# Image tokens, cosine attention, then attention over a product-key memory

A Trainium2 kernel in raw Bass, and a series of changes to it. Each change is traced through the code, then its result is given.

The kernel takes 64 images in passes of `NB = 8`, so a pass holds `T = 520` tokens of 65 per image. In each pass `front` builds the tokens, a layer norm, cosine attention and a second layer norm, while the work of the eight heads scores tokens against product keys, keeps the 16 best sums, weights table rows into `kv` and attends over the result. The tensor queue fills PSUM banks such as `FR` and `TK`, the scalar and vector queues empty and transform them, gpsimd does elementwise work in SBUF, and the sync queue stores the output. The tensor, scalar, vector and gpsimd queues walk the same numbered slots, and semaphores order one queue against another. At the end of a pass gpsimd waits on `pass_end`, clears the pass semaphores that it has not cleared earlier and raises `pass_clear`.

## The inputs

The reference program's inputs, by name, type and shape:

~~~text
x: float32 [64, 1, 112, 112]
cls_tok: float32 [1, 1, 64]
L0_tok_W: float32 [7, 64]
L0_tok_b: float32 [64]
L0_attn_qkv_w: float32 [192, 64]
L0_attn_qkv_b: float32 [192]
L0_attn_proj_w: float32 [64, 64]
L0_attn_proj_b: float32 [64]
L0_attn_logit_scale: float32 [8]
L0_attn_mlp1_w: float32 [96, 2]
L0_attn_mlp1_b: float32 [96]
L0_attn_mlp2_w: float32 [8, 96]
L0_attn_mlp2_b: float32 [8]
L0_ffn_Wq_pk: float32 [64, 512]
L0_ffn_pk_keys: float32 [2, 64, 8, 32]
L0_ffn_Wq: float32 [64, 512]
L0_ffn_keys_table: float32 [32768, 64]
L0_ffn_values_table: float32 [32768, 64]
L0_ffn_Wo: float32 [512, 64]
~~~

## The kernel

This version passes the check below. Parts that the changes do not touch are left out, as marked.

~~~python
from contextlib import ExitStack
import numpy as np
import concourse.bass as bass
from concourse import mybir
F32 = mybir.dt.float32
F32R = mybir.dt.float32r
ALU = mybir.AluOpType
ACT = mybir.ActivationFunctionType
AX = mybir.AxisListType
B, IMG, C = 64, 112, 64
GRID = 8
L = GRID * GRID + 1
H, HD = 8, 8
META = 96
NK, DK, TOPK = 64, 32, 16
NB = 8
T = NB * L
ITERS = B // NB
HALF = T // 2
TT, NT = T // 5, 5
CH = NK * NK // 128
UNITS = 2 * CH
SLOTS = UNITS // 2
RING = 6
R0 = 4
R1 = 3
NCAND = R0 * TOPK + (TOPK - R0) * R1
LOWEST = -3.0e38
MASKED = -1.0e30
EXP_CAP = 80.0
ROUNDING = 2.0 ** -20
EPS = 1e-5
SCALE2 = float(C) ** -0.5
ROWS = 24
MAPS, TOK, LN1, QK, VAL, NRM, ATT = ROWS + 2, ROWS + 4, ROWS + 6, ROWS + 16, ROWS + 20, ROWS + 22, ROWS + 30
TASKS, PERIOD = 2 * NB, 6
PROJ = ATT + TASKS * PERIOD + 11
LN2 = PROJ + 4
def shape_constants():
    def resize(n):
        scale = n / GRID
        x = (np.arange(GRID) + 0.5) * scale - 0.5
        w = np.maximum(0.0, 1.0 - np.abs(x[:, None] - np.arange(n)[None, :]) / scale)
        return w / w.sum(axis=1, keepdims=True)
    def haar(n):
        lo, hi = np.zeros((n // 2, n)), np.zeros((n // 2, n))
        i = np.arange(n // 2)
        lo[i, 2 * i] = lo[i, 2 * i + 1] = hi[i, 2 * i] = 0.7071067811865476
        hi[i, 2 * i + 1] = -0.7071067811865476
        return lo, hi
# ... lines 51 to 71 left out
def build(nc, d):
    with ExitStack() as ctx:
        def sb(name, shape, dt=F32):
            return ctx.enter_context(nc.sbuf_tensor(name, shape, dt))
        pass_sems = []
        def bsem(name):
            s = ctx.enter_context(nc.semaphore(name))
            pass_sems.append(s)
            return s
# ... lines 81 to 115 left out
        def sem(name):
            return ctx.enter_context(nc.semaphore(name))
        consts_in, spread_in = sem("consts_in"), sem("spread_in")
        tables_in = [sem(f"table{h}_in") for h in range(H)]
        set_mm, set_act, set_dve, set_pool = sem("set_mm"), sem("set_act"), sem("set_dve"), sem("set_pool")
        pass_end, pass_clear = sem("pass_end"), sem("pass_clear")
        table = sb("table", [128, H, CH, 128])
        spread = sb("spread", [128, CH * 128], F32R)
        spread_f = table[:, H - 1, :, :].rearrange("p c n -> p (c n)")
        ident = sb("ident", [128, 128])
        filters = sb("filters", [IMG, 32])
        w_tok = sb("w_tok", [128, GRID, C])
# ... lines 128 to 130 left out
        w_v, center = v_center[0:C, :], v_center[C:128, :]
        head_of = sb("head_of", [128, 2 * H])
        w_qk, b_qk = sb("w_qk", [C, 128]), sb("b_qk", [128, 1])
        b_v, w_proj = sb("b_v", [L, C]), sb("w_proj", [C, C])
        q_scale = sb("q_scale", [C, 1])
        mlp2 = sb("mlp2", [META + 1, H])
        pos_bias = sb("pos_bias", [L, H, L])
        causal = sb("causal", [L, L])
        pk_q, pk_k = (table[0:DK, H - 2, 0:8, :].rearrange("p c n -> p (c n)").rearrange("p (g n) -> p g n", g=16),
                      table[0:DK, H - 2, 8:16, :].rearrange("p c n -> p (c n)").rearrange("p (g n) -> p g n", g=16))
        w_sim = sb("w_sim", [C, H, 2 * NK])
        w_q2, w_o2 = sb("w_q2", [C, H * C]), sb("w_o2", [C, H, C])
        eps, mean = sb("eps", [128, 1]), sb("mean", [C, 1])
        h_sb, xh = sb("h_sb", [C, T]), sb("xh", [C, T])
        wts = sb("wts", [128, RING, HALF])
        kv = sb("kv", [128, T])
        rz_row = sb("rz_row", [128, 2, T])
        st_hi, st_lo = sb("st_hi", [128, 2, T], F32R), sb("st_lo", [128, 2, T], F32R)
        q2, s2, pt2 = sb("q2", [C, T]), sb("s2", [128, T]), sb("pt2", [L, T])
        o2, v2 = q2, s2[0:L, 0:NB * C].rearrange("p (b c) -> p b c", b=NB)
        y_sb = s2[0:TT, 0:NT * C]
        sc = sb("sc", [TT, 4, 2 * NK])
        best = sb("best", [TT, 2, 2, TOPK])
        rest = sb("rest", [TT, 2, NK])
        cand, cand_rest = sb("cand", [TT, NCAND]), sb("cand_rest", [TT, NCAND])
        top = sb("top", [TT, 4, 24])
        stat = sb("stat", [TT, 4, 4])
        cand_e = sb("cand_e", [TT, TOPK])
        red2 = sb("red2", [L, 2, NB])
        hx = sb("hx", [128, T])
# ... lines 161 to 166 left out
        sq = scratch_v[:, 0:T]
        inv = scratch_v[0:L, 0:NB * 128].rearrange("p (b c) -> p b c", b=NB)
        expo, pt = scratch[0:L, 0:2, :], scratch[0:L, 2:4, :]
        hid, rel, mlp1 = (wts[0:META + 1, 0, 0:2 * L - 1], wts[0:3, 1, 0:2 * L - 1],
# ... lines 171 to 179 left out
        ps = ctx.enter_context(nc.psum_tensor("ps", [128, 8, 512], F32))
        NA, FR, ACC, TK, AT = 3, 3, 4, 5, 6
        def pair(parts):
            return ps[0:parts, AT:AT + 2, 0:HALF]
        def halves(ap):
            return ap.rearrange("p (s t) -> p s t", s=2)
        def half(ap, s):
            return ap[:, s * HALF:(s + 1) * HALF]
# ... lines 188 to 196 left out
        def tile_at(u, step):
            t = (u - step) // 4
            return t if (u - step) % 4 == 0 and 0 <= t < NT else None
        def task_at(q, step):
            j = (q - ATT - step) // PERIOD
            return j if (q - ATT - step) % PERIOD == 0 and 0 <= j < TASKS else None
        def slots(kind):
            for hh in range(H + (kind == "last")):
                for u in range(SLOTS):
                    ahead = hh < H and (hh == H - 1 if kind == "first" else kind == "middle" or hh < H - 1)
                    yield (hh, u, hh * SLOTS + u, kind != "first" and hh < H, kind != "last", ahead,
                           kind != "first")
        def first_tile(kind, hh):
            return 0 if kind == "first" else NT * hh
        block = ctx.enter_context(nc.Block())
        @block.sync
        def _(sp):
# ... lines 214 to 230 left out
            with sp.Fori(0, ITERS - 1) as it:
# ... lines 232 to 237 left out
                sp.wait_ge(pass_clear, it + 2)
                sp.nop(nofuse=True)
            for k, block_id in enumerate([ITERS - 1, 0]):
                sp.wait_ge(y_out, k + 1)
                sp.dma_start(out_v[block_id, :, :, :], y_sb.rearrange("p (t c) -> p t c", t=NT))\
                    .then_inc(y_stored, 16)
                sp.wait_ge(y_stored, 16 * (k + 1))
        @block.gpsimd
        def _(pool):
            P = nc.gpsimd
            P.memset(eps[:, :], EPS).then_inc(set_pool, 1)
            P.memset(mean[:, :], 1.0 / C).then_inc(set_pool, 1)
            P.memset(kv[:, :], 0.0).then_inc(set_pool, 1)
            P.memset(q2[:, :], 0.0).then_inc(set_pool, 1)
            P.memset(h_sb[:, :], 0.0).then_inc(set_pool, 1)
            pool.wait_ge(set_pool, 5)
            pool.wait_ge(consts_in, 16 * len(consts))
            def front(q):
                for s in range(2):
                    if q == NRM + 3 + s:
                        pool.wait_ge(nrm_inv, 1)
                        P.tensor_copy(inv[:, 4 * s:4 * s + 4, :].rearrange("p b (h d) -> p b h d", d=HD),
                                      nrm[:, 4 * s:4 * s + 4, :].unsqueeze(3).to_broadcast([L, 4, 2 * H, HD]))\
                            .then_inc(nrm_spread, 1)
                j = task_at(q, -2)
                if j is not None:
                    b, s = j // 2, j % 2
                    pool.wait_ge(qk_unit, 4)
                    if j >= 2:
                        pool.wait_ge(s_mm, j - 1)
                    P.tensor_tensor(kx[:, j % 2, :, :],
                                    xf[:, b * L:(b + 1) * L].unsqueeze(1).to_broadcast([C, H // 2, L]),
                                    head_of[0:C, 4 * s:4 * s + 4].unsqueeze(2)
                                    .to_broadcast([C, H // 2, L]), ALU.mult).then_inc(kx_ready, 1)
                j = task_at(q, 3)
                if j is not None:
                    pool.wait_ge(s_red, j + 1)
                    e = expo[:, j % 2, :].rearrange("p (h m) -> p h m", h=H // 2)
                    P.tensor_tensor(e, e, red[:, j % 2, 0, :].unsqueeze(2).to_broadcast([L, H // 2, L]),
                                    ALU.subtract).then_inc(s_sub, 1)
            def candidates(n):
                pool.wait_ge(best_ready, 6 * (n + 1))
                if n >= 1:
                    pool.wait_ge(top_ready, 5 * (n - 1) + 2)
                b0, b1 = best[:, n % 2, 0, :], best[:, n % 2, 1, :]
                P.tensor_tensor(cand[:, 0:R0 * TOPK].rearrange("p (a b) -> p a b", a=R0),
                                b0[:, 0:R0].unsqueeze(2).to_broadcast([TT, R0, TOPK]),
                                b1.unsqueeze(1).to_broadcast([TT, R0, TOPK]), ALU.add)
                P.tensor_tensor(cand[:, R0 * TOPK:NCAND].rearrange("p (a b) -> p a b", b=R1),
                                b0[:, R0:TOPK].unsqueeze(2).to_broadcast([TT, TOPK - R0, R1]),
                                b1[:, 0:R1].unsqueeze(1).to_broadcast([TT, TOPK - R0, R1]), ALU.add)\
                    .then_inc(cand_ready, 1)
            def threshold(n):
                tp, st = top[:, n % 4, :], stat[:, n % 4, :]
                pool.wait_ge(top_ready, 5 * (n + 1))
                P.tensor_scalar(st[:, 1:2], tp[:, 15:16], tp[:, 16:17], -0.5, ALU.add, ALU.mult)
                P.tensor_scalar(st[:, 0:1], st[:, 0:1], ROUNDING, tp[:, 15:16], ALU.mult, ALU.subtract)\
                    .then_inc(pool_link, 1)
                pool.wait_ge(pool_link, 2 * n + 1)
                P.tensor_scalar(st[:, 0:1], st[:, 0:1], st[:, 1:2], tp[:, 0:1], ALU.min, ALU.add)\
                    .then_inc(pool_link, 1)
                pool.wait_ge(pool_link, 2 * n + 2)
                P.tensor_scalar(st[:, 1:2], st[:, 0:1], EXP_CAP, tp[:, 0:1], ALU.min, ALU.subtract)\
                    .then_inc(shift_ready, 1)
                pool.wait_ge(shift_ready, n + 1)
                P.tensor_scalar(sc[:, n % 4, 0:NK], sc[:, n % 4, 0:NK], st[:, 1:2], None, ALU.add)\
                    .then_inc(sc_shifted, 1)
            def attend(hh, u):
                s = s2[0:L, :].rearrange("p (b m) -> p b m", b=NB)
                if u == 5:
                    pool.wait_ge(s2_red, hh + 1)
                    P.tensor_tensor(s, s, red2[:, 0, :].unsqueeze(2).to_broadcast([L, NB, L]), ALU.subtract)\
                        .then_inc(s2_sub, 1)
                if u == 10:
                    pool.wait_ge(s2_inv, hh + 1)
                    P.tensor_tensor(s, s, red2[:, 1, :].unsqueeze(2).to_broadcast([L, NB, L]), ALU.mult)\
                        .then_inc(p2_ready, 1)
            def run(kind):
                for hh, u, q, dense, front_on, ahead, behind in slots(kind):
# ... lines 317 to 325 left out
                    if kind == "middle" and hh == H - 1 and u == 0:
                        pool.wait_ge(ln_ready, 4)
                        for s in front_sems:
                            pool.sem_clear(s)
                    if kind == "middle" and hh == H - 1 and u == 30:
                        pool.wait_ge(q2_out, H)
                        for s in attend_sems:
                            pool.sem_clear(s)
            def clear(kind):
                early = front_sems + attend_sems if kind == "middle" else []
                for s in pass_sems:
                    if s not in early:
                        pool.sem_clear(s)
                pool.nop().then_inc(pass_clear, 1)
            run("first")
            pool.wait_ge(pass_end, 4)
            pool.nop(nofuse=True)
            clear("first")
            with pool.Fori(0, ITERS - 1) as it:
                run("middle")
                pool.wait_ge(pass_end, it * 4 + 8)
                pool.nop(nofuse=True)
                clear("middle")
            run("last")
        @block.tensor
        def _(pe):
            mm = nc.tensor.matmul
            tr = nc.tensor.transpose
            pe.wait_ge(consts_in, 16 * len(consts))
            mm(ps[0:META, 0, 0:2 * L - 1], mlp1, rel, start=True, stop=True).then_inc(set_mm, 1)
            for g in range(2 * H):
                last = mm(ps[0:C, 2 + g // 8, (g % 8) * NK:(g % 8 + 1) * NK], pk_q[:, g, :], pk_k[:, g, :],
                          start=True, stop=True)
            last.then_inc(set_mm, 1)
            pe.wait_ge(set_act, 1)
            pe.wait_ge(set_dve, 1)
            for m in range(L):
                last = mm(ps[0:L, 4 + m // NK, (m % NK) * H:(m % NK + 1) * H], hid[:, L - 1 - m:2 * L - 1 - m],
                          mlp2[:, :], start=True, stop=True)
            last.then_inc(set_mm, 1)
            pe.wait_ge(set_act, 4)
            pe.wait_ge(set_pool, 5)
            def layernorm(q, n, start):
                for s in range(2):
                    if q == start + 2 * s:
                        if s == 1:
                            pe.wait_ge(cen_out, 2 * n + 1)
                        elif n == 0:
                            pe.wait_ge(h1_ready, 1)
                            pe.wait_ge(cls_set, 1)
                        else:
                            pe.wait_ge(h2_ready, 2)
                        mm(ps[0:C, FR, 0:HALF], center, half(hf, s), start=True, stop=True).then_inc(cen_mm, 1)
                    if q == start + 6 + 2 * s:
                        if s == 0:
                            pe.wait_ge(inv_ready, n + 1)
                        else:
                            pe.wait_ge(ln_ready, 2 * n + 1)
                        for b in range(4):
                            last = mm(ps[0:C, FR, b * L:(b + 1) * L],
                                      std[:, 4 * s + b:4 * s + b + 1].to_broadcast([L, C]), ident[0:L, 0:L],
                                      start=True, stop=True)
                        last.then_inc(inv_mm, 1)
                if q == start + 4:
                    pe.wait_ge(sq_ready, 2 * n + 2)
                    pe.wait_ge(cen_out, 2 * n + 2)
                    for b in range(NB):
                        last = mm(ps[0:L, FR, b:b + 1], sq[0:C, b * L:(b + 1) * L], mean[:, :],
                                  start=True, stop=True)
                    last.then_inc(var_mm, 1)
            def front(q):
                if q == ROWS:
                    pe.wait_ge(image_in, 16)
                    for b in range(NB):
                        last = mm(ps[0:IMG, FR, b * 32:(b + 1) * 32], image[:, b, :], filters[:, :],
                                  start=True, stop=True)
                    last.then_inc(rows_mm, 1)
                if q == MAPS:
                    pe.wait_ge(rows_out, 1)
                    rows_v = rows.rearrange("p (b r i) -> p b r i", b=NB, r=4)
                    for r in range(4):
                        last = mm(ps[32 * r:32 * r + 32, FR, 0:NB * GRID], filters[:, :], rows_v[:, :, r, :],
                                  start=True, stop=True)
                    last.then_inc(maps_mm, 1)
                if q == TOK:
# ... lines 411 to 415 left out
                for s in range(2):
                    if q == QK + 2 * s:
                        pe.wait_ge(ln_ready, 2)
                        if s == 1:
                            pe.wait_ge(qk_out, 1)
                        mm(ps[0:128, FR, 0:HALF], w_qk[:, :], half(xf, s), start=True, stop=True).then_inc(qk_mm, 1)
                if q == VAL:
                    pe.wait_ge(qk_out, 2)
                    for b in range(NB):
                        last = mm(ps[0:L, FR, b * C:(b + 1) * C], xf[:, b * L:(b + 1) * L], w_v,
                                  start=True, stop=True)
                    last.then_inc(v_mm, 1)
                if q == NRM:
                    pe.wait_ge(v_out, 1)
                    pe.wait_ge(qk_sq, 2)
                    for b in range(NB):
                        last = mm(ps[0:L, FR, b * 2 * H:(b + 1) * 2 * H], sq[:, b * L:(b + 1) * L], head_of[:, :],
                                  start=True, stop=True)
                    last.then_inc(nrm_mm, 1)
                for s in range(2):
                    if q == NRM + 4 + 2 * s:
                        pe.wait_ge(nrm_spread, s + 1)
                        if s == 1:
                            pe.wait_ge(qk_unit, 2)
                        for b in range(4):
                            last = mm(ps[0:128, FR, b * L:(b + 1) * L],
                                      inv[:, 4 * s + b, :],
                                      ident[0:L, 0:L], start=True, stop=True)
                        last.then_inc(nrm_turned, 1)
                j = task_at(q, 0)
                if j is not None:
                    b = j // 2
                    pe.wait_ge(kx_ready, j + 1)
                    if j == 1:
                        pe.wait_ge(s_add, 1)
                    if j >= 2:
                        pe.wait_ge(o_out, j - 1)
                    mm(ps[0:L, FR, 0:HALF], qk[0:C, b * L:(b + 1) * L], kx[:, j % 2, :, :]
                       .rearrange("p h m -> p (h m)"), start=True, stop=True).then_inc(s_mm, 1)
                j = task_at(q, 8)
                if j is not None:
# ... lines 457 to 461 left out
                    for h in range(4):
                        last = tr(ps[0:L, FR, h * L:(h + 1) * L], expo[:, j % 2, h * L:(h + 1) * L],
                                  ident[0:L, 0:L])
                    last.then_inc(pt_mm, 1)
                j = task_at(q, 15)
                if j is not None and j % 2 == 1:
                    pe.wait_ge(o_out, j + 1)
                    pe.wait_ge(pt_out, min(j + 2, TASKS))
                    tr(ps[0:C, FR, 0:L], o_tok[:, (j // 2) % 2, :], ident[0:L, 0:L]).then_inc(ot_mm, 1)
                j = task_at(q, 10)
                if j is not None:
# ... lines 473 to 480 left out
                for s in range(2):
                    if q == PROJ + 2 * s:
                        pe.wait_ge(ot_out, NB)
                        if s == 1:
                            pe.wait_ge(h2_ready, 1)
                        mm(ps[C:128, FR, 0:HALF], w_proj[:, :], half(xf, s), start=True, stop=True)\
                            .then_inc(proj_mm, 1)
                layernorm(q, 1, LN2)
            def scores(n, h, t):
                if n >= 1:
                    pe.wait_ge(sc_out, n)
                if n % NT >= 4 or n >= NT:
                    pe.wait_ge(st_ready, n - n % NT + max(0, n % NT - 3))
                if h == H:
                    pe.wait_ge(ln_ready, 4)
                src = xf if h == H else xh
                mm(ps[0:TT, TK, 0:128], src[:, t * TT:(t + 1) * TT], w_sim[:, h % H, :],
                   start=True, stop=True).then_inc(sc_mm, 1)
            def turn_scores(n):
                pe.wait_ge(sc_shifted, n + 1)
                pe.wait_ge(rz_ready, n + 1)
                pe.wait_ge(sc_out, n - n % NT + min(n % NT + 4, NT))
                if n >= 1:
                    pe.wait_ge(st_ready, n)
                tr(ps[0:128, TK, 128:128 + TT], sc[:, n % 4, :], ident[0:TT, 0:TT])
                mm(ps[0:128, TK, 256:256 + TT], stat[:, n % 4, 3:4].to_broadcast([TT, 128]), ident[0:TT, 0:TT],
                   start=True, stop=True).then_inc(st_mm, 1)
            def spread_scores(g):
                h, w = g // UNITS, g % UNITS
                s, c = w // CH, w % CH
                if w == 0 and h > 0:
                    pe.wait_ge(st_ready, NT * h)
                if g >= NA:
                    pe.wait_ge(w_ready, g - NA + 1)
                k = spread[:, c * 128:(c + 1) * 128]
                o = ps[0:128, g % NA, 0:HALF]
                mm(o, k, half(st_hi[:, h % 2, :], s), start=True, stop=False)
                mm(o, k, half(st_lo[:, h % 2, :], s), start=False, stop=True).then_inc(a_ready, 1)
            def add_rows(g):
                h, c = g // UNITS, g % CH
                pe.wait_ge(w_ready, g + 1)
                if g % UNITS == 0:
                    pe.wait_ge(tables_in[h], 16)
                if c == 0 and g > 0:
                    pe.wait_ge(kv_ready, g // CH)
                mm(ps[0:128, ACC, 0:HALF], table[:, h, c, :], wts[:, g % RING, :],
                   start=(c == 0), stop=(c == CH - 1)).then_inc(out_done, 1)
            def attend(hh, u):
# ... lines 529 to 603 left out
        def _(act):
            A = nc.scalar.activation
# ... lines 606 to 608 left out
            A(w_sim[:, :, :].rearrange("p h n -> p (h n)"),
              ps[0:C, 2:4, :].rearrange("p a n -> p (a n)"), ACT.Copy).then_inc(set_act, 1)
            act.wait_ge(set_mm, 3)
            A(pos_bias[:, :, 0:NK], ps[0:L, 4, :].rearrange("p (m h) -> p h m", h=H), ACT.Copy)\
                .then_inc(set_act, 1)
            A(pos_bias[:, :, NK:L], ps[0:L, 5, 0:H].rearrange("p (m h) -> p h m", h=H), ACT.Copy)\
                .then_inc(set_act, 1)
            act.wait_ge(set_dve, 3)
            A(q_scale[:, :], q_scale[:, :], ACT.Exp).then_inc(set_act, 1)
            act.wait_ge(set_pool, 1)
            def layernorm(q, n, start):
                for s in range(2):
                    if q == start + 2 * s:
                        act.wait_ge(cen_mm, 2 * n + s + 1)
                        A(half(sq[0:C, :], s), ps[0:C, FR, 0:HALF], ACT.Square).then_inc(sq_ready, 1)
                if q == start + 4:
                    act.wait_ge(var_mm, n + 1)
                    A(std[:, :], ps[0:L, FR, 0:NB], ACT.Sqrt, bias=eps[0:L, 0:1]).then_inc(std_ready, 1)
            def front(q):
                if q == ROWS:
                    act.wait_ge(rows_mm, 1)
                    A(rows, ps[0:IMG, FR, 0:NB * 32], ACT.Copy).then_inc(rows_out, 1)
                if q == MAPS:
                    act.wait_ge(maps_mm, 1)
                    A(maps, ps[0:128, FR, 0:NB * GRID], ACT.Copy).then_inc(maps_out, 1)
                if q == TOK:
                    act.wait_ge(tok_mm, 1)
                    act.wait_ge(cls_set, 1)
                if TOK <= q < TOK + 2:
                    h_tok = hf.rearrange("p (b n) -> p b n", b=NB)[:, :, 1:L]\
                        .rearrange("p b (i j) -> p j b i", j=GRID)
                    tok = ps[C:128, FR, :].rearrange("p (j b i) -> p j b i", j=GRID, b=NB)
                    for j in range(4 * (q - TOK), 4 * (q - TOK) + 4):
                        last = A(h_tok[:, j, :, :], tok[:, j, :, :], ACT.Identity, bias=tok_b)
                    if q == TOK + 1:
                        last.then_inc(h1_ready, 1)
                layernorm(q, 0, LN1)
                for s in range(2):
                    if q == QK + 2 * s:
                        act.wait_ge(qk_mm, s + 1)
                        A(half(qk[:, :], s), ps[0:128, FR, 0:HALF], ACT.Identity, bias=b_qk[:, 0:1])\
                            .then_inc(qk_out, 1)
                    if q == QK + 2 * s + 1:
                        act.wait_ge(qk_out, s + 1)
                        A(half(sq, s), half(qk[:, :], s), ACT.Square).then_inc(qk_sq, 1)
                if q == NRM:
                    act.wait_ge(nrm_mm, 1)
                    A(nrm.rearrange("p b h -> p (b h)"), ps[0:L, FR, 0:2 * C], ACT.Sqrt).then_inc(nrm_ready, 1)
                j = task_at(q, 4)
                if j is not None:
                    act.wait_ge(s_sub, j + 1)
                    A(expo[:, j % 2, :], expo[:, j % 2, :], ACT.Exp).then_inc(s_exp, 1)
                j = task_at(q, 8)
                if j is not None:
                    act.wait_ge(pt_mm, j + 1)
                    if j >= 2:
                        act.wait_ge(o_mm, j - 1)
                    A(pt[:, j % 2, :], ps[0:L, FR, 0:HALF], ACT.Copy).then_inc(pt_out, 1)
                j = task_at(q, 15)
                if j is not None and j % 2 == 1:
                    act.wait_ge(ot_mm, j // 2 + 1)
                    A(xf[:, (j // 2) * L:(j // 2 + 1) * L], ps[0:C, FR, 0:L], ACT.Copy).then_inc(ot_out, 1)
                layernorm(q, 1, LN2)
            def scores(n):
                act.wait_ge(sc_mm, n + 1)
                if n >= 4:
                    act.wait_ge(st_mm, n - 3)
                A(sc[:, n % 4, :], ps[0:TT, TK, 0:128], ACT.Copy).then_inc(sc_out, 1)
            def partition_sum(n):
                act.wait_ge(shift_ready, n + 1)
                A(cand_e[:, :], top[:, n % 4, 0:TOPK], ACT.Exp, bias=stat[:, n % 4, 1:2],
                  accum_out=stat[:, n % 4, 2:3]).then_inc(z_ready, 1)
            def turned_scores(n, h, t):
                act.wait_ge(st_mm, n + 1)
                if h >= 2 and t == 0:
                    act.wait_ge(kv_ready, 2 * h - 2)
                A(rz_row[:, h % 2, t * TT:(t + 1) * TT], ps[0:128, TK, 256:256 + TT], ACT.Copy)
                A(st_hi[:, h % 2, t * TT:(t + 1) * TT], ps[0:128, TK, 128:128 + TT], ACT.Copy)\
                    .then_inc(hi_ready, 1)
            def exp_unit(g):
                act.wait_ge(a_ready, g + 1)
                if g >= RING:
                    act.wait_ge(out_done, g - RING + 1)
                A(wts[:, g % RING, :], ps[0:128, g % NA, 0:HALF], ACT.Exp).then_inc(e_ready, 1)
            def attend(hh, u):
# ... lines 694 to 696 left out
                if u == 12:
                    act.wait_ge(pt2_mm, hh + 1)
                    A(halves(pt2[:, :]), pair(L), ACT.Copy).then_inc(pt2_out, 1)
                if u == 14:
                    act.wait_ge(v2_mm, hh + 1)
                    A(v2.rearrange("p b c -> p (b c)"), ps[0:L, AT, :], ACT.Copy).then_inc(v2_out, 1)
                if u == 16:
                    act.wait_ge(o2_mm, hh + 1)
                    A(halves(o2[:, :]), pair(C), ACT.Copy).then_inc(o2_out, 1)
                if u == 20 and hh % H == 0:
                    act.wait_ge(y_mm, hh // H + 1)
                    A(y_sb, ps[0:TT, AT, 0:NT * C], ACT.Copy).then_inc(y_out, 1)
                if u == 28 and hh < H:
                    act.wait_ge(q2_mm, hh + 1)
                    A(halves(q2[:, :]), pair(C), ACT.Copy, scale=SCALE2).then_inc(q2_out, 1)
            def run(kind):
                for hh, u, q, dense, front_on, ahead, behind in slots(kind):
# ... lines 714 to 736 left out
        def _(dve):
            V = nc.vector
# ... lines 739 to 742 left out
            V.tensor_scalar(q_scale[:, :], q_scale[:, :], float(np.log(1.0 / 0.01)), None, ALU.min)\
                .then_inc(set_dve, 1)
            dve.wait_ge(set_act, 5)
            def layernorm(q, n, start):
                for s in range(2):
                    if q == start + 2 * s + 1:
                        dve.wait_ge(sq_ready, 2 * n + s + 1)
                        V.tensor_copy(half(xf, s), ps[0:C, FR, 0:HALF]).then_inc(cen_out, 1)
                    if q == start + 7 + 2 * s:
                        dve.wait_ge(inv_mm, 2 * n + s + 1)
                        V.tensor_tensor(half(xf, s), ps[0:C, FR, 0:HALF], half(xf, s), ALU.mult)\
                            .then_inc(ln_ready, 1)
                if q == start + 5:
                    dve.wait_ge(std_ready, n + 1)
                    V.reciprocal(std[:, :], std[:, :]).then_inc(inv_ready, 1)
            def front(q):
                if q == ROWS:
                    V.tensor_copy(hf.rearrange("p (b n) -> p b n", b=NB)[:, :, 0:1],
                                  cls_tok.unsqueeze(1).to_broadcast([C, NB, 1])).then_inc(cls_set, 1)
                layernorm(q, 0, LN1)
                if q == VAL + 1:
                    dve.wait_ge(v_mm, 1)
                    V.tensor_tensor(vf[:, :, :], ps[0:L, FR, :].rearrange("p (b c) -> p b c", b=NB),
                                    b_v[:, :].unsqueeze(1).to_broadcast([L, NB, C]), ALU.add).then_inc(v_out, 1)
                if q == NRM + 1:
                    dve.wait_ge(nrm_ready, 1)
                    V.tensor_scalar(nrm_t[:, :], nrm_t[:, :], 1e-12, None, ALU.max).then_inc(nrm_max, 1)
                if q == NRM + 2:
                    dve.wait_ge(nrm_max, 1)
                    V.reciprocal(nrm_t[:, :], nrm_t[:, :]).then_inc(nrm_inv, 1)
                for s in range(2):
                    if q == NRM + 5 + 2 * s:
                        dve.wait_ge(nrm_turned, s + 1)
                        V.scalar_tensor_tensor(out=half(qk[0:C, :], s), in0=ps[0:C, FR, 0:HALF],
                                               scalar=q_scale[:, 0:1], in1=half(qk[0:C, :], s),
                                               op0=ALU.mult, op1=ALU.mult).then_inc(qk_unit, 1)
                        V.tensor_tensor(half(xf, s), ps[C:128, FR, 0:HALF], half(qk[C:128, :], s), ALU.mult)\
                            .then_inc(qk_unit, 1)
                j = task_at(q, 1)
                if j is not None:
                    dve.wait_ge(s_mm, j + 1)
                    if j >= 2:
# ... lines 785 to 789 left out
                if j is not None:
                    dve.wait_ge(s_add, j + 1)
                    V.tensor_reduce(red[:, j % 2, 0, :], expo[:, j % 2, :].rearrange("p (h m) -> p h m", h=4),
                                    AX.X, ALU.max).then_inc(s_red, 1)
                j = task_at(q, 5)
                if j is not None:
# ... lines 796 to 799 left out
                if j is not None:
                    dve.wait_ge(s_sum, j + 1)
                    V.reciprocal(red[:, j % 2, 1, :], red[:, j % 2, 1, :]).then_inc(s_inv, 1)
                j = task_at(q, 11)
                if j is not None:
# ... lines 805 to 819 left out
            def best16(n, step):
# ... lines 821 to 826 left out
                for side in range(2):
                    s = sc[:, n % 4, side * NK:(side + 1) * NK]
                    top8 = best[:, n % 2, side, 0:8]
                    if step == 1:
                        V.max(top8, s).then_inc(best_ready, 1)
                    if step == 2:
                        V.match_replace(rest[:, side, :], top8, s, LOWEST).then_inc(best_ready, 1)
                    if step == 3:
                        V.max(best[:, n % 2, side, 8:16], rest[:, side, :]).then_inc(best_ready, 1)
            def top24(n, step):
                if step == 0:
                    dve.wait_ge(cand_ready, n + 1)
                    if n >= 4:
                        dve.wait_ge(st_mm, n - 3)
                    V.tensor_reduce(stat[:, n % 4, 0:1], best[:, n % 2, :, :].rearrange("p s k -> p (s k)"),
                                    AX.X, ALU.max, apply_absolute_value=True)
# ... lines 843 to 846 left out
                if step % 2 == 0:
                    V.max(top[:, n % 4, 8 * k:8 * k + 8], src).then_inc(top_ready, 1)
                else:
                    V.match_replace(cand_rest[:, :], top[:, n % 4, 8 * k:8 * k + 8], src, LOWEST)\
                        .then_inc(top_ready, 1)
            def invert_sum(n):
                dve.wait_ge(z_ready, n + 1)
                V.reciprocal(stat[:, n % 4, 3:4], stat[:, n % 4, 2:3]).then_inc(rz_ready, 1)
            def low_part(n, h, t):
                dve.wait_ge(hi_ready, n + 1)
                V.tensor_tensor(st_lo[:, h % 2, t * TT:(t + 1) * TT], ps[0:128, TK, 128:128 + TT],
                                st_hi[:, h % 2, t * TT:(t + 1) * TT].bitcast(F32), ALU.subtract)\
                    .then_inc(st_ready, 1)
            def mask_unit(g):
                dve.wait_ge(e_ready, g + 1)
                V.scalar_tensor_tensor(out=wts[:, g % RING, :], in0=ps[0:128, g % NA, 0:HALF], scalar=0.0,
                                       in1=wts[:, g % RING, :], op0=ALU.is_ge, op1=ALU.mult).then_inc(w_ready, 1)
            def take_sum(k):
                h, s = k // 2, k % 2
                dve.wait_ge(out_done, CH * (k + 1))
                if s == 0:
                    dve.wait_ge(v2_mm, h + 1)
                V.tensor_tensor(half(kv[:, :], s), ps[0:128, ACC, 0:HALF], half(rz_row[:, h % 2, :], s), ALU.mult)\
                    .then_inc(kv_ready, 1)
            def attend(hh, u):
# ... lines 872 to 881 left out
                if u == 4:
                    dve.wait_ge(s2_add, hh + 1)
                    V.tensor_reduce(red2[:, 0, :], s, AX.X, ALU.max).then_inc(s2_red, 1)
                if u == 8:
                    dve.wait_ge(s2_exp, hh + 1)
                    V.tensor_reduce(red2[:, 1, :], s, AX.X, ALU.add).then_inc(s2_sum, 1)
                if u == 9:
                    dve.wait_ge(s2_sum, hh + 1)
                    V.reciprocal(red2[:, 1, :], red2[:, 1, :]).then_inc(s2_inv, 1)
                if u == 19:
                    dve.wait_ge(ffn_mm, hh + 1)
# ... lines 893 to 940 left out
def kernel(x, cls_tok, L0_tok_W, L0_tok_b, L0_attn_qkv_w, L0_attn_qkv_b, L0_attn_proj_w, L0_attn_proj_b,
# ... lines 942 to 972 left out
    for name, v in f.items():
        v = np.ascontiguousarray(v)
        arrays[f"in_{name}"] = v
        dram[name] = nc.dram_tensor(f"in_{name}", v.shape, mybir.dt.from_np(v.dtype), kind="ExternalInput").ap()
    dram["out"] = nc.dram_tensor("out", (B, L, C), F32, kind="ExternalOutput").ap()
# ... lines 978 to 981 left out
~~~

## The check

Each version is built for the chip and then run in the instruction-level simulator with its race detector on. The run must end, and the outputs must be finite and agree with the reference within bounds. A version can fail by a data race (a PSUM bank conflict among them), a semaphore race, a deadlock, NaN or inf, wrong values, a read of memory that it has not written, or a refusal by the build. The simulator fills memory that was never written with NaN and refuses most reads of bytes that still belong to an earlier tile.

## Change 1, to the kernel above

~~~diff
--- before.py
+++ after.py
@@ -382,9 +382,8 @@
                         else:
                             pe.wait_ge(ln_ready, 2 * n + 1)
                         for b in range(4):
-                            last = mm(ps[0:C, FR, b * L:(b + 1) * L],
-                                      std[:, 4 * s + b:4 * s + b + 1].to_broadcast([L, C]), ident[0:L, 0:L],
-                                      start=True, stop=True)
+                            last = tr(ps[0:C, FR, b * L:(b + 1) * L],
+                                      std[:, 4 * s + b:4 * s + b + 1].to_broadcast([L, C]), ident[0:L, 0:L])
                         last.then_inc(inv_mm, 1)
                 if q == start + 4:
                     pe.wait_ge(sq_ready, 2 * n + 2)
@@ -438,9 +437,7 @@
                         if s == 1:
                             pe.wait_ge(qk_unit, 2)
                         for b in range(4):
-                            last = mm(ps[0:128, FR, b * L:(b + 1) * L],
-                                      inv[:, 4 * s + b, :],
-                                      ident[0:L, 0:L], start=True, stop=True)
+                            last = tr(ps[0:128, FR, b * L:(b + 1) * L], inv[:, 4 * s + b, :], ident[0:L, 0:L])
                         last.then_inc(nrm_turned, 1)
                 j = task_at(q, 0)
                 if j is not None:
~~~

The change replaces the identity matmuls that turn `std` in `layernorm` and `inv` in `front` with `tr` calls on the same operands and PSUM slices. Two things are to be checked: whether `tr` of the broadcast `std` view puts in `ps[0:C, FR, ...]` the values that the matmul put there, and whether `inv_mm` and `nrm_turned` still fire only after all four slices are written.

`layernorm` passes a `[L, C]` view of one `std` column as the stationary operand and `ident[0:L, 0:L]` as the moving one. The matmul sums `std[k]` times the identity over 65 values of k, which leaves `std[n]` in column n of all 64 partitions. The Trainium skill's page "TensorE: Matmul & The Clock Gate" gives a transpose as that product, `in.T @ identity`: entry (c, n) is input entry (n, c), again `std[n]`. `inv[:, 4 * s + b, :]` is 65 by 128 and lands as 128 by 65 in the same way. Four slices of 65 columns take 260 of the bank's 512, at unchanged places.

Both loops leave `last` on `b = 3`, and that page states that matmuls complete in program order, so one increment covers four finished slices. The vector queue reads after `inv_mm` reaches `2 * n + s + 1` or `nrm_turned` reaches `s + 1`. The second half overwrites `FR` only after `ln_ready` reaches `2 * n + 1` or `qk_unit` reaches 2, when the first half has been read.

Verdict: it passes the check.

Result: the version passed the check.

## Change 2, on top of change 1

~~~diff
--- before.py
+++ after.py
@@ -500,8 +500,8 @@
                 if n >= 1:
                     pe.wait_ge(st_ready, n)
                 tr(ps[0:128, TK, 128:128 + TT], sc[:, n % 4, :], ident[0:TT, 0:TT])
-                mm(ps[0:128, TK, 256:256 + TT], stat[:, n % 4, 3:4].to_broadcast([TT, 128]), ident[0:TT, 0:TT],
-                   start=True, stop=True).then_inc(st_mm, 1)
+                tr(ps[0:128, TK, 256:256 + TT], stat[:, n % 4, 3:4].to_broadcast([TT, 128]), ident[0:TT, 0:TT])\
+                    .then_inc(st_mm, 1)
             def spread_scores(g):
                 h, w = g // UNITS, g % UNITS
                 s, c = w // CH, w % CH
@@ -620,7 +620,7 @@
                         A(half(sq[0:C, :], s), ps[0:C, FR, 0:HALF], ACT.Square).then_inc(sq_ready, 1)
                 if q == start + 4:
                     act.wait_ge(var_mm, n + 1)
-                    A(std[:, :], ps[0:L, FR, 0:NB], ACT.Sqrt, bias=eps[0:L, 0:1]).then_inc(std_ready, 1)
+                    A(std[:, :], ps[0:L, FR, 0:NB], ACT.Identity, bias=eps[0:L, 0:1]).then_inc(std_ready, 1)
             def front(q):
                 if q == ROWS:
                     act.wait_ge(rows_mm, 1)
~~~

The change turns the broadcast `stat` column with `tr` instead of an identity matmul, and writes `std` with `ACT.Identity` instead of `ACT.Sqrt`. Two things are to be checked: whether `std` holds one over the root of variance plus `EPS` when the tensor queue spreads it, and whether `rz_row` still receives each token's `stat` value on all 128 partitions.

`ps[0:L, FR, 0:NB]` holds each token's variance v, because the tensor queue multiplies the squares in `sq` by `mean`, which is 1/64. The Trainium skill's page "ScalarE: Activation LUTs" gives an activation as `func(scale * in + bias)`, so `ACT.Identity` leaves v + `EPS` in `std`. The vector queue's `V.reciprocal(std[:, :], std[:, :])` then makes 1/(v + `EPS`), with no root anywhere. The tensor queue spreads that, and the vector queue multiplies the centred `xf` by it. A variance of 0.25 gives a factor of 4 where 2 is due. This holds for both norms, `n = 0` and `n = 1`; the first feeds the values through `w_v`, the second the scores.

The `stat` column enters as a `[TT, 128]` view, and its transpose puts token t's value in column t of all 128 partitions. The increment of `st_mm` sits on this last instruction of the pair, matmuls complete in program order, and the scalar queue copies columns 256 to 359 after `st_mm` reaches `n + 1`. `rz_row` is right.

No wait changes, so the run ends with wrongly scaled tokens.

Verdict: it gives wrong values.

Result: the version gave wrong values.

~~~text
output 0 (64, 65, 64): relative error 1.425e+00 (under 2e-2 is asked for); farthest at (58, 60, 50): 1.846144437789917 for 0.03109152987599373
~~~

## Change 3, to the kernel above

~~~diff
--- before.py
+++ after.py
@@ -653,7 +653,7 @@
                         A(half(sq, s), half(qk[:, :], s), ACT.Square).then_inc(qk_sq, 1)
                 if q == NRM:
                     act.wait_ge(nrm_mm, 1)
-                    A(nrm.rearrange("p b h -> p (b h)"), ps[0:L, FR, 0:2 * C], ACT.Sqrt).then_inc(nrm_ready, 1)
+                    A(nrm.rearrange("p b h -> p (b h)"), ps[0:L, FR, 0:2 * C], ACT.Copy).then_inc(nrm_ready, 1)
                 j = task_at(q, 4)
                 if j is not None:
                     act.wait_ge(s_sub, j + 1)
~~~

The change copies the head sums of squares from PSUM into `nrm` with `ACT.Copy` where it applied `ACT.Sqrt`. Two things are to be checked: whether `nrm_t` holds one over the norm of each head after the vector queue's `reciprocal`, and whether the floor 1e-12 in the `ALU.max` step fits the quantity that `nrm_t` holds there.

The matmuls that raise `nrm_mm` multiply `sq` by `head_of`, so `FR` holds a sum of squares per head. `ACT.Copy` passes those sums to `nrm` unchanged. After `nrm_ready` the vector queue applies `ALU.max` and then `V.reciprocal(nrm_t[:, :], nrm_t[:, :])`, which is one over the squared norm. gpsimd spreads this into `inv`, the tensor queue turns it, and the vector queue multiplies the q half into `qk` and the k half into `xf`. A head of norm 2 has sum 4 and gets 0.25 where 0.5 is due. Each attention score therefore carries an extra 1/(|q||k|). The part from k differs from key to key, so the softmax weights change.

The floor in that `ALU.max` step is still 1e-12, a bound meant for a norm. For a square it corresponds to a norm of 1e-6, so it is misplaced too. It acts only on heads that small, while the missing root alters every head whose norm is not 1, so the root decides.

All semaphores count as they did, so the run ends with wrong attention outputs.

Verdict: it gives wrong values.

Result: the version gave wrong values.

~~~text
output 0 (64, 65, 64): relative error 1.704e-01 (under 2e-2 is asked for); farthest at (40, 0, 30): -0.5476741194725037 for -0.193314790725708
~~~

## Change 4, on top of change 1

~~~diff
--- before.py
+++ after.py
@@ -140,7 +140,7 @@
                       table[0:DK, H - 2, 8:16, :].rearrange("p c n -> p (c n)").rearrange("p (g n) -> p g n", g=16))
         w_sim = sb("w_sim", [C, H, 2 * NK])
         w_q2, w_o2 = sb("w_q2", [C, H * C]), sb("w_o2", [C, H, C])
-        eps, mean = sb("eps", [128, 1]), sb("mean", [C, 1])
+        eps, mean, minus_half = sb("eps", [128, 1]), sb("mean", [C, 1]), sb("minus_half", [128, 1])
         h_sb, xh = sb("h_sb", [C, T]), sb("xh", [C, T])
         wts = sb("wts", [128, RING, HALF])
         kv = sb("kv", [128, T])
@@ -247,12 +247,22 @@
             P = nc.gpsimd
             P.memset(eps[:, :], EPS).then_inc(set_pool, 1)
             P.memset(mean[:, :], 1.0 / C).then_inc(set_pool, 1)
+            P.memset(minus_half[:, :], -0.5).then_inc(set_pool, 1)
             P.memset(kv[:, :], 0.0).then_inc(set_pool, 1)
             P.memset(q2[:, :], 0.0).then_inc(set_pool, 1)
             P.memset(h_sb[:, :], 0.0).then_inc(set_pool, 1)
-            pool.wait_ge(set_pool, 5)
+            pool.wait_ge(set_pool, 6)
             pool.wait_ge(consts_in, 16 * len(consts))
             def front(q):
+                for n, start in enumerate((LN1, LN2)):
+                    if q == start + 5:
+                        pool.wait_ge(std_ready, n + 1)
+                        P.tensor_tensor(std[:, :], std[:, :], minus_half[0:L, 0:1].to_broadcast([L, NB]), ALU.pow)\
+                            .then_inc(inv_ready, 1)
+                if q == NRM + 2:
+                    pool.wait_ge(nrm_max, 1)
+                    P.tensor_tensor(nrm_t[:, :], nrm_t[:, :], minus_half[0:L, 0:1].to_broadcast([L, 2 * C]), ALU.pow)\
+                        .then_inc(nrm_inv, 1)
                 for s in range(2):
                     if q == NRM + 3 + s:
                         pool.wait_ge(nrm_inv, 1)
@@ -364,7 +374,7 @@
                           mlp2[:, :], start=True, stop=True)
             last.then_inc(set_mm, 1)
             pe.wait_ge(set_act, 4)
-            pe.wait_ge(set_pool, 5)
+            pe.wait_ge(set_pool, 6)
             def layernorm(q, n, start):
                 for s in range(2):
                     if q == start + 2 * s:
@@ -500,8 +510,8 @@
                 if n >= 1:
                     pe.wait_ge(st_ready, n)
                 tr(ps[0:128, TK, 128:128 + TT], sc[:, n % 4, :], ident[0:TT, 0:TT])
-                mm(ps[0:128, TK, 256:256 + TT], stat[:, n % 4, 3:4].to_broadcast([TT, 128]), ident[0:TT, 0:TT],
-                   start=True, stop=True).then_inc(st_mm, 1)
+                tr(ps[0:128, TK, 256:256 + TT], stat[:, n % 4, 3:4].to_broadcast([TT, 128]), ident[0:TT, 0:TT])\
+                    .then_inc(st_mm, 1)
             def spread_scores(g):
                 h, w = g // UNITS, g % UNITS
                 s, c = w // CH, w % CH
@@ -620,7 +630,7 @@
                         A(half(sq[0:C, :], s), ps[0:C, FR, 0:HALF], ACT.Square).then_inc(sq_ready, 1)
                 if q == start + 4:
                     act.wait_ge(var_mm, n + 1)
-                    A(std[:, :], ps[0:L, FR, 0:NB], ACT.Sqrt, bias=eps[0:L, 0:1]).then_inc(std_ready, 1)
+                    A(std[:, :], ps[0:L, FR, 0:NB], ACT.Identity, bias=eps[0:L, 0:1]).then_inc(std_ready, 1)
             def front(q):
                 if q == ROWS:
                     act.wait_ge(rows_mm, 1)
@@ -650,7 +660,7 @@
                         A(half(sq, s), half(qk[:, :], s), ACT.Square).then_inc(qk_sq, 1)
                 if q == NRM:
                     act.wait_ge(nrm_mm, 1)
-                    A(nrm.rearrange("p b h -> p (b h)"), ps[0:L, FR, 0:2 * C], ACT.Sqrt).then_inc(nrm_ready, 1)
+                    A(nrm.rearrange("p b h -> p (b h)"), ps[0:L, FR, 0:2 * C], ACT.Copy).then_inc(nrm_ready, 1)
                 j = task_at(q, 4)
                 if j is not None:
                     act.wait_ge(s_sub, j + 1)
@@ -749,9 +759,6 @@
                         dve.wait_ge(inv_mm, 2 * n + s + 1)
                         V.tensor_tensor(half(xf, s), ps[0:C, FR, 0:HALF], half(xf, s), ALU.mult)\
                             .then_inc(ln_ready, 1)
-                if q == start + 5:
-                    dve.wait_ge(std_ready, n + 1)
-                    V.reciprocal(std[:, :], std[:, :]).then_inc(inv_ready, 1)
             def front(q):
                 if q == ROWS:
                     V.tensor_copy(hf.rearrange("p (b n) -> p b n", b=NB)[:, :, 0:1],
@@ -763,10 +770,7 @@
                                     b_v[:, :].unsqueeze(1).to_broadcast([L, NB, C]), ALU.add).then_inc(v_out, 1)
                 if q == NRM + 1:
                     dve.wait_ge(nrm_ready, 1)
-                    V.tensor_scalar(nrm_t[:, :], nrm_t[:, :], 1e-12, None, ALU.max).then_inc(nrm_max, 1)
-                if q == NRM + 2:
-                    dve.wait_ge(nrm_max, 1)
-                    V.reciprocal(nrm_t[:, :], nrm_t[:, :]).then_inc(nrm_inv, 1)
+                    V.tensor_scalar(nrm_t[:, :], nrm_t[:, :], 1e-24, None, ALU.max).then_inc(nrm_max, 1)
                 for s in range(2):
                     if q == NRM + 5 + 2 * s:
                         dve.wait_ge(nrm_turned, s + 1)
~~~

The change moves the inversion of `std` and `nrm_t` from activation `Sqrt` plus vector `reciprocal` to a gpsimd `ALU.pow` with `minus_half`, and turns `stat` with `tr`. Two things are to be checked: whether gpsimd reaches both `pow` steps without a wait cycle through `std_ready`, `nrm_max`, `inv_ready` and `nrm_inv`, and whether `pow` receives variance plus `EPS` and squared norms floored at 1e-24.

The scalar queue raises `std_ready` in slot `start + 4`, gpsimd's `pow` stands in `start + 5`, and the tensor queue waits for `inv_ready` in `start + 6`; `inv_mm` follows from there. What leads to `std_ready` is `var_mm`, then `sq_ready` and `cen_out` at `2 * n + 2`, all from slots up to `start + 4` and none needing `inv_ready` of the same norm. The vector queue raises `nrm_max` in `NRM + 1`, `pow` follows in `NRM + 2`, and gpsimd waits for `nrm_inv` in `NRM + 3`. Each of these waits looks back to an earlier slot, or for `var_mm` to the tensor queue's work in the same slot, so no cycle closes through them. Six memsets meet both waits for 6, so `minus_half` is full before any `pow`.

`ACT.Identity` with `bias=eps[0:L, 0:1]` leaves variance plus 1e-5, and the power -0.5 makes one over its root; the vector `reciprocal` is gone, so inversion happens once. `ACT.Copy` leaves squared norms, and 1e-24 is 1e-12 squared, so the largest inverse is 1e12, which is finite.

The `stat` transpose puts each token's value on 128 partitions and carries `st_mm` after the score transpose.

Verdict: it passes the check.

Result: the version passed the check.

## Change 5, on top of change 4

~~~diff
--- before.py
+++ after.py
@@ -392,8 +392,9 @@
                         else:
                             pe.wait_ge(ln_ready, 2 * n + 1)
                         for b in range(4):
-                            last = tr(ps[0:C, FR, b * L:(b + 1) * L],
-                                      std[:, 4 * s + b:4 * s + b + 1].to_broadcast([L, C]), ident[0:L, 0:L])
+                            last = mm(ps[0:C, FR, b * L:(b + 1) * L],
+                                      std[:, 4 * s + b:4 * s + b + 1].to_broadcast([L, C]), ident[0:L, 0:L],
+                                      start=True, stop=True)
                         last.then_inc(inv_mm, 1)
                 if q == start + 4:
                     pe.wait_ge(sq_ready, 2 * n + 2)
@@ -447,7 +448,9 @@
                         if s == 1:
                             pe.wait_ge(qk_unit, 2)
                         for b in range(4):
-                            last = tr(ps[0:128, FR, b * L:(b + 1) * L], inv[:, 4 * s + b, :], ident[0:L, 0:L])
+                            last = mm(ps[0:128, FR, b * L:(b + 1) * L],
+                                      inv[:, 4 * s + b, :],
+                                      ident[0:L, 0:L], start=True, stop=True)
                         last.then_inc(nrm_turned, 1)
                 j = task_at(q, 0)
                 if j is not None:
~~~

The change turns `std` and `inv` with identity matmuls again instead of `tr`, while gpsimd's `ALU.pow` still produces their values. Two things are to be checked: whether every `std` and `inv` entry is finite, so that products with the zeros of `ident` add nothing, and whether `start=True` in bank `FR` clears no accumulation still open before `inv_mm` or `nrm_turned` fires.

Variance is a mean of squares, so `std` enters gpsimd's `pow` at 1e-5 or more and leaves at 316.3 or less. `nrm_t` is floored at 1e-24 and leaves at 1e12 or less. `P.tensor_copy` fills four images of `inv` before each increment of `nrm_spread`, and the tensor queue waits for `s + 1` of them; for `std` it waits on `inv_ready`. All 65 rows of each operand are therefore written and finite. Column n of the product is the entry times 1 plus 64 products with 0, which is the entry itself.

Each of the four matmuls has `start=True` and `stop=True` and writes its own 65 columns of bank 3. The Trainium skill's page "PSUM — Partial Sum Buffer" says that a first matmul clears bits, not data, and only in its own bank. The slices already written survive. In the printed lines, the groups that stay open over several matmuls lie elsewhere: `spread_scores` uses banks 0 to 2 and `add_rows` uses `ACC`, bank 4. `inv_mm` and `nrm_turned` sit on the fourth matmul, and matmuls complete in program order.

Verdict: it passes the check.

Result: the version passed the check.

## Change 6, on top of change 4

~~~diff
--- before.py
+++ after.py
@@ -660,7 +660,7 @@
                         A(half(sq, s), half(qk[:, :], s), ACT.Square).then_inc(qk_sq, 1)
                 if q == NRM:
                     act.wait_ge(nrm_mm, 1)
-                    A(nrm.rearrange("p b h -> p (b h)"), ps[0:L, FR, 0:2 * C], ACT.Copy).then_inc(nrm_ready, 1)
+                    A(nrm.rearrange("p b h -> p (b h)"), ps[0:L, FR, 0:2 * C], ACT.Sqrt).then_inc(nrm_ready, 1)
                 j = task_at(q, 4)
                 if j is not None:
                     act.wait_ge(s_sub, j + 1)
~~~

The change writes `nrm` from PSUM with `ACT.Sqrt` instead of `ACT.Copy`, leaving the floor and the gpsimd `ALU.pow` as they are. Two things are to be checked: whether the exponent in `minus_half` applied to what `nrm_t` holds gives one over the norm of each head, and whether the floor 1e-24 suits the quantity that `ALU.max` sees.

`FR` holds each head's sum of squares when `nrm_mm` is raised, and `ACT.Sqrt` now writes its root, the norm itself, into `nrm`. The vector queue applies the floor to `nrm_t` and raises `nrm_max`. gpsimd then raises the entries to the power in `minus_half`, which its memset filled with -0.5. The result is one over the root of the norm, because the root is taken twice. A head of norm 4 has sum 16, becomes 4, and leaves as 0.5 where 0.25 is due. These factors go through `inv` and the turn in `FR` into q and k, so each score carries an extra factor of the root of |q||k|. It varies with the key, so the softmax weights change.

The floor 1e-24 belongs to a squared norm, yet `ALU.max` now sees a norm. It acts only on norms under 1e-24, and there the power gives at most 1e12, still finite. The floor is misplaced but does not decide.

Every wait is met as in the version it starts from, so the run ends with finite but wrong attention outputs.

Verdict: it gives wrong values.

Result: the version gave wrong values.

~~~text
output 0 (64, 65, 64): relative error 1.015e-01 (under 2e-2 is asked for); farthest at (4, 0, 10): -0.06315860152244568 for 0.11463098227977753
~~~
